# A change to a kernel

A Trainium2 kernel in raw Bass. Each change is traced through the code before it is run; then its result is given, and at the end why.

## The inputs

From the reference program:

~~~python
kernel_name = 'mk_recurrent_d2_jaxref_r8_57fc0e'
~~~

The reference program's inputs, by name, type and shape:

~~~text
L0_attn_hidden_states: float32 [16, 512, 128]
L0_attn_q_proj_w: float32 [128, 128]
L0_attn_k_proj_w: float32 [128, 128]
L0_attn_v_proj_w: float32 [128, 128]
L0_attn_b_proj_w: float32 [4, 128]
L0_attn_q_conv_w: float32 [128, 4]
L0_attn_k_conv_w: float32 [128, 4]
L0_attn_v_conv_w: float32 [128, 4]
L0_attn_fir_short_w: float32 [4, 32, 5]
L0_attn_fir_long_w: float32 [4, 32, 64]
L0_attn_fuse_w1: float32 [128, 144]
L0_attn_fuse_b1: float32 [128]
L0_attn_fuse_w2: float32 [4, 128]
L0_attn_fuse_b2: float32 [4]
L0_attn_logit_temp: float32 [1]
L0_attn_res_scale_short: float32 [1]
L0_attn_res_scale_long: float32 [1]
L0_attn_o_norm_w: float32 [32]
L0_attn_o_proj_w: float32 [128, 128]
L0_ffn_router_w: float32 [32, 128]
L0_ffn_router_bias: float32 [32]
L0_ffn_gate_w: float32 [32, 128, 128]
L0_ffn_up_w: float32 [32, 128, 128]
L0_ffn_down_w: float32 [32, 128, 128]
L0_ffn_sgate_w: float32 [512, 128]
L0_ffn_sup_w: float32 [512, 128]
L0_ffn_sdown_w: float32 [128, 512]
L1_attn_x_r: float32 [1, 1, 128]
L1_attn_x_w: float32 [1, 1, 128]
L1_attn_x_k: float32 [1, 1, 128]
L1_attn_x_v: float32 [1, 1, 128]
L1_attn_x_a: float32 [1, 1, 128]
L1_attn_x_g: float32 [1, 1, 128]
L1_attn_W_r: float32 [128, 128]
L1_attn_W_w: float32 [128, 128]
L1_attn_W_k: float32 [128, 128]
L1_attn_W_v: float32 [128, 128]
L1_attn_W_a: float32 [128, 128]
L1_attn_W_g: float32 [128, 128]
L1_attn_W_out: float32 [128, 128]
L1_attn_b_out: float32 [128]
L1_attn_gn_w: float32 [128]
L1_attn_gn_b: float32 [128]
L1_ffn_w1_w: float32 [512, 128]
L1_ffn_w1_s: float32 [512]
L1_ffn_w2_w: float32 [512, 128]
L1_ffn_w2_s: float32 [512]
L1_ffn_h1_w: float32 [512, 512]
L1_ffn_h1_s: float32 [512]
L1_ffn_h2_w: float32 [512, 512]
L1_ffn_h2_s: float32 [512]
L1_ffn_w3_w: float32 [128, 512]
L1_ffn_w3_s: float32 [128]
~~~

## The kernel

This version passes the check below. Parts that the changes do not touch are left out, as marked.

~~~python
import numpy as np
import concourse.bass as bass
from concourse import mybir
from contextlib import ExitStack
P = 128
B, L, D = 16, 512, 128
NT = L // P
H = 4
DH = D // H
CH = 32
NCH = L // CH
HT = H * NT
E, TOPK = 32, 4
ES = 4
EA = E + ES
KS, KL, KC = 5, 64, 4
NST = 16
FF = 4
LEVELS = 5
LN_EPS, RMS_EPS, GN_EPS = 1e-5, 1e-5, 0.00064
FILL = {"start": "eeeee", "tok0": "e", "tok": "eeeee", "norm": "eeeee", "L": "ee", "L3": "eee", "A": "eee", "inv": "eeeee", "uw": "meeeem",
        "au": "eeeem", "fir": "eeeeee", "st": "eeem", "hid": "eee", "lgT": "e", "lgt": "eee", "front1": "eee", "front2": "eeeee"}
for _l in range(1, LEVELS):
    for _part, _units in (("a", "e"), ("b", "ee"), ("c", "ee"), ("d", "e")):
        FILL[f"lv{_l}{_part}"] = _units
FILL.update({'au': 'eeeee', 'fir': 'eemeee'})
for _c in range(NCH):
    FILL[f"sc{_c}a"] = "m" if _c < 15 else "e"
    FILL[f"sc{_c}b"] = "e"
UNITS = 3 * EA + 1
SCAN_TAPS = [0,0,0,0,0,1,1,7,7,7,4,4,1,3,1,1]
STEPS = 19
FILL["oT"] = "e" * (UNITS - sum(f.count("e") for f in FILL.values()))
assert sum(f.count("e") for f in FILL.values()) == UNITS
assert sum(f.count("m") for f in FILL.values()) == STEPS
DVE_LINKS = 192
COLS = {}
_at = 0
for _n, _w in (("qc", KC), ("kc", KC), ("vc", KC), ("fs", KS), ("fl", KL), ("b1", 1), ("mix", 6), ("gnw", 1), ("gnb", 1),
               ("s1", FF), ("s2", FF), ("hs1", FF), ("hs2", FF), ("temp", 1), ("rss", 1), ("rsl", 1), ("b2", 4),
               ("onorm", 1), ("rbias", E), ("bout", D), ("w3s", D), ("w2T", CH)):
    COLS[_n] = (_at, _at + _w)
    _at += _w
NCOL = _at
CONS = {}
_at = 0
for _n, _w in (("ident", P), ("bd", P), ("avg", P), ("strict", P), ("causal", P), ("eye", CH), ("lvl0", CH), ("lvlT", (LEVELS - 1) * CH)):
    CONS[_n] = (_at, _at + _w)
    _at += _w
NCON = _at
WNAMES = ["wq", "wk", "wv", "w1x", "wo", "Wr", "Ww", "Wk", "Wv", "Wa", "Wg", "Wout"]
def build(nc, x, small, cons, wsq, wrb, w1s, moe_g, moe_u, moe_d, f1, f2, h1w, h2w, w3, out):
    f32 = mybir.dt.float32
    ACT = mybir.ActivationFunctionType
    ALU = mybir.AluOpType
    X = mybir.AxisListType.X
    x_v = x.rearrange("b (t p) d -> b p t d", p=P)
    out_v = out.rearrange("b (t p) d -> b p t d", p=P)
    ctx = ExitStack()
    with ctx:
        def sb(name, shape):
            return ctx.enter_context(nc.sbuf_tensor(name, shape, f32))
        def sem(name):
            return ctx.enter_context(nc.semaphore(name))
        sm = sb("sm", [P, NCOL])
        cn = sb("cn", [P, NCON])
        wm = sb("wm", [P, len(WNAMES), D])
        wrb_sb = sb("wrb_sb", [P, E + H])
        w1s_sb = sb("w1s_sb", [NST * H, H, P])
        eg = sb("eg", [P, EA, P])
        eu = sb("eu", [P, EA, P])
        ed = sb("ed", [P, EA, P])
        f1_sb = sb("f1_sb", [P, FF, P])
        f2_sb = sb("f2_sb", [P, FF, P])
        h1_sb = sb("h1_sb", [P, FF, FF * P])
        h2_sb = sb("h2_sb", [P, FF, FF * P])
        w3_sb = sb("w3_sb", [P, FF, D])
        def col(name, j=0, w=1):
            a, b = COLS[name]
            return sm[:, a + j:a + j + w]
        def con(name):
            a, b = CONS[name]
            return cn[:, a:b]
        def weight(name):
            return wm[:, WNAMES.index(name), :]
        ident = con("ident")
        xin = sb("xin", [P, L])
        xt = sb("xt", [P, L])
        xnT = sb("xnT", [P, L])
        vs = sb("vs", [P, L])
        Xi, ks, Yi = sb("Xi", [P, HT * CH]), sb("ks", [P, L]), sb("Yi", [P, HT * CH])
        vtok, qtok, ktok = sb("vtok", [P, L]), sb("qtok", [P, L]), sb("ktok", [P, L])
        vb, kb = sb("vb", [P, L]), sb("kb", [P, L])
        WQ = sb("WQ", [P, NCH, 2 * CH])
        knT, kbT = sb("knT", [P, L]), sb("kbT", [P, L])
        LT, Tbd = sb("LT", [P, HT, P]), sb("Tbd", [P, HT, P])
        U, uadj = sb("U", [P, L]), sb("uadj", [P, L])
        Sbd = sb("Sbd", [P, P])
        fs, fl = sb("fs", [P, L]), sb("fl", [P, L])
        sg = [sb(f"sg{j}", [P, L]) for j in range(2)]
        hx = [sb(f"hx{j}", [P, L]) for j in range(2)]
        dt = sb("dt", [P, L])
        acc, accp = sb("acc", [P, L]), sb("accp", [P, L])
        x1 = sb("x1", [P, L])
        x2 = sb("x2", [P, L])
        quarter = lambda ap, c: ap[:, 4 * c:4 * c + 4, :].rearrange("p a b -> p (a b)")
        sq4 = [quarter(LT, c) for c in range(4)]
        yv, yq, yk = sq4[0], sq4[1], sq4[2]
        qs, xn, xnN, AT, dl, dq = Xi, knT, ks, Tbd, qtok, Yi
        lstok, lltok, gs = kb, vb, kbT
        hdn = [Xi, kbT, Yi, fs]
        WQf = WQ[:, :, :].rearrange("p c k -> p (c k)")
        pr = [WQf[:, 0:L], WQf[:, L:2 * L], fl[:, :], ktok[:, :]]
        o, osq, oT = U, fl, uadj
        statsT = ktok[0:NST * H, :]
        YT, ZT, auT, lgT = U, uadj, U, Xi
        xn1 = sb("xn1", [P, L])
        xn1p = sb("xn1p", [P, L + 4])
        mixd = [sb(f"mixd{j}", [P, L]) for j in range(6)]
        fh = [sb(f"fh{c}", [P, L]) for c in range(FF)]
        rg, dec, kt, al, gg, vv = (sb(n, [P, L]) for n in ("rg", "dec", "kt", "al", "gg", "vv"))
        dT, g1, g2, g2r = xn1, mixd[0:4], fh, rg
        uu, stt, mixed, cen, sqc, rvar, mg, s1 = vv, al, kt, al, vv, dec, mixd[4], mixd[5]
        bst = [sb(f"bst{j}", [P, NT, 6]) for j in range(2)]
        mv = [sb(f"mv{j}", [P, NT, 2]) for j in range(2)]
        vr = [sb(f"vr{j}", [P, NT]) for j in range(2)]
        rstd = [sb(f"rstd{j}", [P, NT]) for j in range(2)]
        lg = sb("lg", [P, NT, E])
        mx = sb("mx", [P, NT])
        sc = sb("sc", [P, NT, E + TOPK])
        ssum = sb("ssum", [P, NT])
        m8 = sb("m8", [P, NT, 8])
        m4 = sb("m4", [P, NT, 8])
        rep = sb("rep", [P, NT, E + TOPK])
        wsc = sb("wsc", [P, NT, E])
        beta = sb("beta", [P, NT, H])
        ss = sb("ss", [P, 2, HT])
        rn = sb("rn", [P, 2, HT])
        st_s, st_a, st_q = (sb(n, [P, NT, 4, H]) for n in ("st_s", "st_a", "st_q"))
        m2_c = sb("m2_c", [P, NT, 4 * H])
        stats = sb("stats", [P, NT, 4, 4, H])
        lgx = sb("lgx", [P, HT, 4])
        lmx = sb("lmx", [P, HT])
        fe = sb("fe", [P, HT, 4])
        fsum = sb("fsum", [P, HT])
        fw = sb("fw", [P, HT, 4])
        ms = sb("ms", [P, HT])
        rms = sb("rms", [P, HT])
        spare = sb("spare", [P, 2])
        unit = sb("unit", [P, 2])
        tmp1 = sb("tmp1", [P, 4])
        invt = sb("invt", [P, 1])
        b2t = sb("b2t", [P, 4])
        ps = ctx.enter_context(nc.psum_tensor("ps", [P, 8, L], f32))
        G, Ub, Db, M0, M1, C0, C1, C2 = range(8)
        def bank(b):
            return ps[:, b, :]
        def tile(ap, t):
            return ap[:, t * P:(t + 1) * P]
        def byhead(ap):
            return ap.rearrange("p (a d) -> p a d", d=DH)
        def tilehead(ap):
            return ap.rearrange("p (t h d) -> p t h d", h=H, d=DH)
        def flat(ap):
            return ap.rearrange("p t j h -> p t (j h)")
        def stat(s):
            return flat(stats[:, :, s, :, :])
        def on_vector(d):
            return d % 2 == 0
        s_w = sem("weights_loaded")
        s_moe = [sem(f"expert_weights_loaded{j}") for j in range(3)]
        s_l1 = sem("layer1_weights_loaded")
        unit_ready = sem("unit_ready")
        temp_ready, tbd_clear = sem("temp_ready"), sem("tbd_clear")
        x_loaded, x_copied, x1_ready, x2_ready, x2_stored = sem("x_loaded"), sem("x_copied"), sem("x1_ready"), sem("x2_ready"), sem("x2_stored")
        xnT_ready = sem("xnT_ready")
        vr0_ready, rstd0_ready, xn_ready, xT_ps, xnN_ready = sem("vr0_ready"), sem("rstd0_ready"), sem("xn_ready"), sem("xT_ps"), sem("xnN_ready")
        proj, tap, conv, silu = (sem(n) for n in ("proj", "tap", "conv", "silu"))
        tok_ps = {c: sem(f"tok_ps_{c}") for c in "vqk"}
        tok = {c: sem(f"tok_{c}") for c in "vqk"}
        rb_ps, rb_read, beta_ready, lgs_ready, ex_ready, wsc_ready = sem("rb_ps"), sem("rb_read"), sem("beta_ready"), sem("lgs_ready"), sem("ex_ready"), sem("wsc_ready")
        sq_ready = {c: sem(f"sq_{c}") for c in "qk"}
        ss_ready, rn_ready, qn_ready, kn_ready, kb_ready, vb_ready = (sem(n) for n in ("ss_ready", "rn_ready", "qn_ready", "kn_ready", "kb_ready", "vb_ready"))
        nT_ps = {c: sem(f"nT_ps_{c}") for c in "qkb"}
        nT = {c: sem(f"nT_{c}") for c in "qkb"}
        l_ps, lt_ready, a_ps, at_ready = sem("l_ps"), sem("lt_ready"), sem("a_ps"), sem("at_ready")
        xi_ready, tbd_ready = sem("xi_ready"), sem("tbd_ready")
        yT_ps, yT_ready, y_ps, y_ready, zT_ps, zT_ready, z_ps = (sem(n) for n in ("yT_ps", "yT_ready", "y_ps", "y_ready", "zT_ps", "zT_ready", "z_ps"))
        u_ps, wt_ps, u_ready, wt_ready, s0_ready = sem("u_ps"), sem("wt_ps"), sem("u_ready"), sem("wt_ready"), sem("s0_ready")
        ws_ps, uadj_ready, dq_ready = sem("ws_ps"), sem("uadj_ready"), sem("dq_ready")
        s_ps, s_ready = sem("s_ps"), sem("s_ready")
        auT_ps, auT_ready, au_ps, dl_ready = sem("auT_ps"), sem("auT_ready"), sem("au_ps"), sem("dl_ready")
        fir0 = sem("fir0")
        fs_ready, fl_ready, fsT_ps, flT_ps, ls_ready, ll_ready = (sem(n) for n in ("fs_ready", "fl_ready", "fsT_ps", "flT_ps", "ls_ready", "ll_ready"))
        sq4_ready = sem("sq4_ready")
        stq_ready, l2_ready, stats_ready, stT_ps, stT_ready = (sem(n) for n in ("stq_ready", "l2_ready", "stats_ready", "stT_ps", "stT_ready"))
        hid_ps, hdn_ready = sem("hid_ps"), sem("hdn_ready")
        lgT_ps, lgT_ready, lgt_ps, lgx_ready, fe_ready, fw_ready, p23_one, p23_ready, o_sum, osq_ready, ms_ready, rms_ready, on_ready, oT_ps, oT_ready, sp_ps = (
            sem(n) for n in ("lgT_ps", "lgT_ready", "lgt_ps", "lgx_ready", "fe_ready", "fw_ready", "p23_one", "p23_ready", "o_sum", "osq_ready", "ms_ready", "rms_ready", "on_ready", "oT_ps", "oT_ready", "sp_ps"))
        asum_one, gs_ready = sem("asum_one"), sem("gs_ready")
        g_ps, up_ps, d_ps, sg_ready, h_ready, dacc, dt_ready, pacc = (sem(n) for n in ("g_ps", "up_ps", "d_ps", "sg_ready", "h_ready", "dacc", "dt_ready", "pacc"))
        vr1_ready, rstd1_ready, xn1_ready, x1T_ps, x1T_ready = (sem(n) for n in ("vr1_ready", "rstd1_ready", "xn1_ready", "x1T_ps", "x1T_ready"))
        ffg_ps, ffu_ps, sgf_ready, fh_ready, h1_ps, g1_ready, h2_ps, g2_ready = (sem(n) for n in ("ffg_ps", "ffu_ps", "sgf_ready", "fh_ready", "h1_ps", "g1_ready", "h2_ps", "g2_ready"))
        mix_ready, pj_ps, pj_act = sem("mix_ready"), sem("pj_ps"), sem("pj_act")
        ak_ready, uu_ready, st_ready, mixed_ready, mu_ps, cen_ready, sqc_ready, var_ps, rvar_ready, rsd_ready, mn_ready, mg_ready, op_ps, w3_ps, g2r_ready, g2s_ready = (
            sem(n) for n in ("ak_ready", "uu_ready", "st_ready", "mixed_ready", "mu_ps", "cen_ready", "sqc_ready", "var_ps", "rvar_ready", "rsd_ready", "mn_ready", "mg_ready", "op_ps", "w3_ps", "g2r_ready", "g2s_ready"))
        sp_read, rows_ready = sem("sp_read"), sem("rows_ready")
        dve_link = sem("dve_link")
        block = ctx.enter_context(nc.Block())
        @block.sync
        def _(sp):
            xin_v = xin[:, :].rearrange("p (t d) -> p t d", d=D)
            x2_v = x2[:, :].rearrange("p (t d) -> p t d", d=D)
            sp.dma_start(xin_v, x_v[0]).then_inc(x_loaded, 16)
            for dst, src in ((sm[:, :], small), (cn[:, :], cons), (wm[:, :, :], wsq), (wrb_sb[:, :], wrb), (w1s_sb[:, :, :], w1s)):
                sp.dma_start(dst, src).then_inc(s_w, 16)
            for e0 in range(0, EA, 12):
                for dst, src in ((eg, moe_g), (eu, moe_u), (ed, moe_d)):
                    sp.dma_start(dst[:, e0:e0 + 12, :], src[:, e0:e0 + 12, :]).then_inc(s_moe[e0 // 12], 16)
            for dst, src in ((f1_sb, f1), (f2_sb, f2), (h1_sb, h1w), (h2_sb, h2w), (w3_sb, w3)):
                sp.dma_start(dst[:, :, :], src).then_inc(s_l1, 16)
# ... lines 222 to 233 left out
        def _(pe):
            mm = nc.tensor.matmul
            def transposes(b, src, done, w=P):
                for t in range(NT):
                    last = nc.tensor.transpose(ps[0:w, b, t * P:(t + 1) * P], src[:, t * w:(t + 1) * w], ident)
                last.then_inc(done, 1)
            def front_x(m):
                pe.wait_ge(xn_ready, m)
                transposes(M0, xn, xT_ps)
            def front_router(m):
                pe.wait_ge(xnN_ready, m)
                for t in range(NT):
                    last = mm(ps[:, M1, t * (E + H):(t + 1) * (E + H)], tile(xnN, t), wrb_sb[:, :], start=True, stop=True)
                last.then_inc(rb_ps, 1)
            def front_proj(m):
                pe.wait_ge(rb_read, m)
                for c, b, w in (("v", C1, "wv"), ("q", M0, "wq"), ("k", M1, "wk")):
                    mm(bank(b), weight(w), xnN[:, :], start=True, stop=True).then_inc(proj, 1)
            def layer1_step(k, i, n):
                x1T = xn1p[:, 4:4 + L]
                def hidden(b, w_sb, src, c, done):
                    for kk in range(FF):
                        last = mm(bank(b), w_sb[:, kk, c * P:(c + 1) * P], src[kk][:, :], start=(kk == 0), stop=(kk == FF - 1))
                    last.then_inc(done, 1)
# ... lines 258 to 317 left out
            with pe.Fori(0, B) as i:
# ... lines 319 to 323 left out
                def expert_unit(k):
                    e, kind = divmod(k, 3)
                    if kind == 0 and e < EA:
                        if e % 12 == 0:
                            pe.wait_ge(s_moe[e // 12], 16 * 3)
# ... lines 329 to 345 left out
                def fill(name):
                    for c in FILL[name]:
                        if c == "e":
                            expert_unit(at[c])
                        else:
                            layer1_step(at[c], i, n)
                        at[c] += 1
# ... lines 353 to 410 left out
                pe.wait_ge(wt_ready, n)
                for c in range(NCH):
                    t, g = divmod(c, NT)
                    r = slice(CH * g, CH * g + CH)
                    if c == 0:
                        pe.wait_ge(s0_ready, n)
                    else:
                        pe.wait_ge(s_ready, i * (NCH - 1) + c)
                    if c >= 2:
                        pe.wait_ge(dq_ready, i * NCH + c - 1)
                    half = slice(2 * CH * (c % 2), 2 * CH * (c % 2) + 2 * CH)
                    mm(ps[half, C0, 0:P], WQ[:, c, :], Sbd[:, :], start=True, stop=True).then_inc(ws_ps, 1)
                    fill(f"sc{c}a")
                    if c % 4 == 1:
                        h = c // 4
# ... lines 426 to 430 left out
                        last.then_inc(a_ps, 1)
                    if c < NCH - 1:
                        pe.wait_ge(uadj_ready, i * NCH + c + 1)
                        mm(ps[:, C1, 0:P], tile(ktok, t)[r, :], tile(uadj, t)[r, :], start=(c == 0), stop=True, skip_group_check=True).then_inc(s_ps, 1)
                    fill(f"sc{c}b")
                pe.wait_ge(uadj_ready, i * NCH + NCH)
                pe.wait_ge(at_ready, i * H + H)
                for h in range(H):
# ... lines 439 to 442 left out
                pe.wait_ge(fs_ready, n)
                pe.wait_ge(dq_ready, i * NCH + NCH)
                transposes(C0, fs, fsT_ps)
                pe.wait_ge(fl_ready, n)
# ... lines 447 to 451 left out
                HB = (C0, C1, C2, C0)
# ... lines 453 to 492 left out
        def _(act):
            f = nc.scalar.activation
            def front(m):
                act.wait_ge(xT_ps, m)
                f(xnN[:, :], bank(M0), ACT.Copy).then_inc(xnN_ready, 1)
            def own_xnT(m):
                act.wait_ge(xnN_ready, m)
                f(xnT[:, :], xnN[:, :], ACT.Copy).then_inc(xnT_ready, 1)
            def front_taps(m):
                for c, b, w, y in (("v", C1, "vc", yv), ("q", M0, "qc", yq), ("k", M1, "kc", yk)):
                    act.wait_ge(proj, m * 3 - 2 + "vqk".index(c))
                    f(y[:, :], bank(b), ACT.Copy, scale=col(w, KC - 1)).then_inc(tap, 1)
            def front_router(m):
                act.wait_ge(lgs_ready, m)
                f(sc[:, :, 0:E], lg[:, :, :], ACT.Exp).then_inc(ex_ready, 1)
                f(beta[:, :, :], ps[:, M1, 0:NT * (E + H)].rearrange("p (t c) -> p t c", t=NT)[:, :, E:E + H], ACT.Exp, scale=-1.0).then_inc(rb_read, 1)
            def layer1_step(k, i, n):
# ... lines 510 to 535 left out
            def layer1_rsd(n):
                act.wait_ge(rvar_ready, n)
                f(rvar[:, :], rvar[:, :], ACT.Sqrt).then_inc(rsd_ready, 1)
# ... lines 539 to 549 left out
            with act.Fori(0, B) as i:
# ... lines 551 to 555 left out
                def expert_unit(k):
                    e, kind = divmod(k, 3)
                    if kind == 0 and e < EA:
                        act.wait_ge(g_ps, ie + e + 1)
                        f(sg[e % 2][:, :], bank(G), ACT.Silu).then_inc(sg_ready, 1)
                    elif kind == 2 and e > 0 or k == UNITS - 1:
                        d = e - 1
                        if on_vector(d):
# ... lines 564 to 573 left out
                def fill(name):
                    for c in FILL[name]:
                        if c == "e":
                            expert_unit(at[c])
                        else:
                            layer1_step(at[c], i, n)
                        at[c] += 1
                def copy(dst, b, src_ready, done):
                    act.wait_ge(src_ready, n)
                    f(dst[:, 0:L], bank(b), ACT.Copy).then_inc(done, 1)
# ... lines 584 to 622 left out
                fill("uw")
                for c in range(NCH):
                    t, g = divmod(c, NT)
                    act.wait_ge(ws_ps, i * NCH + c + 1)
                    qrow = 2 * CH * (c % 2) + CH
                    f(dq[CH * g:CH * g + CH, t * P:(t + 1) * P], ps[qrow:qrow + CH, C0, 0:P], ACT.Copy).then_inc(dq_ready, 1)
                    fill(f"sc{c}a")
                    fill(f"sc{c}b")
                    if c == NCH - 2:
                        layer1_rsd(n)
                copy(auT, C2, auT_ps, auT_ready)
# ... lines 634 to 667 left out
        def _(dve):
# ... lines 669 to 671 left out
            def link(ins):
                links[0] += 1
                ins.then_inc(dve_link, 1)
                dve.wait_ge(dve_link, links[1] + links[0])
            def end_links():
                assert links[0] < DVE_LINKS, links[0]
                dve.engine_nop().then_inc(dve_link, DVE_LINKS - links[0])
                links[0] = 0
            def over(ap, shape):
                return ap.unsqueeze(2).to_broadcast(shape)
            def norm_stats(src, j, vr_ready):
                for t in range(NT):
                    last = v.bn_stats(bst[j][:, t, :], tile(src, t))
                link(last)
                v.memset(spare[:, 0:1], 0.0)
                for t in range(NT):
                    last = v.bn_aggr(mv[j][:, t, :], bst[j][:, t, :])
                link(last)
                ts(vr[j][:, :], mv[j][:, :, 1], LN_EPS, None, ALU.add).then_inc(vr_ready, 1)
            def norm_apply(src, dst, j, rstd_ready, m, done):
                dve.wait_ge(rstd_ready, m)
                for t in range(NT):
                    last = ts(tile(dst, t), tile(src, t), mv[j][:, t, 0:1], rstd[j][:, t:t + 1], ALU.subtract, ALU.mult)
                last.then_inc(done, 1)
            def front_logits(m):
                dve.wait_ge(rb_ps, m)
                lgp = ps[:, M1, 0:NT * (E + H)].rearrange("p (t c) -> p t c", t=NT)[:, :, 0:E]
                link(tt(lg[:, :, :], lgp, col("rbias", 0, E).unsqueeze(1).to_broadcast([P, NT, E]), ALU.add))
                link(v.tensor_reduce(mx[:, :], lg[:, :, :], X, ALU.max))
                tt(lg[:, :, :], lg[:, :, :], over(mx[:, :], [P, NT, E]), ALU.subtract).then_inc(lgs_ready, 1)
            CONVS = [(lag, c) for lag in range(1, KC) for c in "vqk"]
            def front_conv(m, a, units):
                if a == 0:
                    dve.wait_ge(tap, m * 3)
                for lag, c in CONVS[a * len(CONVS) // units:(a + 1) * len(CONVS) // units]:
                    b, w, y = {"v": (C1, "vc", yv), "q": (M0, "qc", yq), "k": (M1, "kc", yk)}[c]
                    ins = stt_(y[:, lag:L], ps[:, b, 0:L - lag], col(w, KC - 1 - lag), y[:, lag:L], ALU.mult, ALU.add)
                    if lag == KC - 1:
                        ins.then_inc(conv, 1)
                    elif c == "k":
                        link(ins)
            def front_topk(m):
# ... lines 714 to 716 left out
                v.reciprocal(beta[:, :, :], beta[:, :, :]).then_inc(beta_ready, 1)
                link(v.tensor_reduce(ssum[:, :], sc[:, :, 0:E], X, ALU.add))
                link(v.reciprocal(ssum[:, :], ssum[:, :]))
                link(tt(sc[:, :, 0:E], sc[:, :, 0:E], over(ssum[:, :], [P, NT, E]), ALU.mult))
                v.memset(spare[:, 1:2], 0.0)
                for t in range(NT):
                    last = v.max(m8[:, t, :], sc[:, t, 0:E])
                link(last)
                v.tensor_copy(m4[:, :, 0:TOPK], m8[:, :, 0:TOPK])
# ... lines 726 to 728 left out
                for t in range(NT):
                    last = v.match_replace(rep[:, t, :], m4[:, t, :], sc[:, t, :], -2.0)
                link(last)
                link(tt(rep[:, :, 0:E], rep[:, :, 0:E], sc[:, :, 0:E], ALU.not_equal))
                link(tt(wsc[:, :, :], rep[:, :, 0:E], sc[:, :, 0:E], ALU.mult))
                tt(wsc[:, :, :], wsc[:, :, :], over(mx[:, :], [P, NT, E]), ALU.mult).then_inc(wsc_ready, 1)
            def mix(js):
                for j in js:
                    stt_(mixd[j][:, :], dT[:, :], col("mix", j), xn1p[:, 4:4 + L], ALU.mult, ALU.add).then_inc(mix_ready, 1)
            def recip(t):
                return v.reciprocal(tile(rvar, t), tile(rvar, t))
            def layer1_groupnorm(n):
                dve.wait_ge(rsd_ready, n)
                link(tt(cen[:, :], cen[:, :], rvar[:, :], ALU.mult))
                ts(cen[:, :], cen[:, :], col("gnw"), col("gnb"), ALU.mult, ALU.add).then_inc(mn_ready, 1)
            def layer1_late(k, i, n):
                if k == 0:
                    norm_apply(x1, xn1, 1, rstd1_ready, n, xn1_ready)
                elif k == 15:
                    recip(1)
                elif k == 16:
                    recip(3).then_inc(rvar_ready, 1)
                elif 2 <= k <= 5:
                    c = k - 2
                    dve.wait_ge(sgf_ready, i * FF + c + 1)
                    dve.wait_ge(ffu_ps, i * FF + c + 1)
                    stt_(fh[c][:, :], bank(M1), col("s2", c), fh[c][:, :], ALU.mult, ALU.mult).then_inc(fh_ready, 1)
                    mix(((1,), (2, 3), (4,), (5,))[c])
            def layer1_step(k, i, n):
# ... lines 758 to 768 left out
                elif k == 13:
                    dve.wait_ge(mu_ps, n)
                    tt(cen[:, :], mixed[:, :], bank(M0), ALU.subtract).then_inc(cen_ready, 1)
                elif k == 15:
                    dve.wait_ge(var_ps, n)
                    link(ts(rvar[:, :], bank(M0), GN_EPS, None, ALU.add))
                    recip(0)
                elif k == 16:
                    recip(2)
                elif k == 17:
                    dve.wait_ge(w3_ps, n)
                    tt(g2r[:, :].rearrange(rows, d=D), bank(M1).rearrange(rows, d=D),
                       col("w3s", 0, D).unsqueeze(1).to_broadcast([P, NT, D]), ALU.mult).then_inc(g2r_ready, 1)
                elif k == 18:
                    dve.wait_ge(op_ps, n)
                    link(tt(s1[:, :].rearrange(rows, d=D), bank(M0).rearrange(rows, d=D),
                            col("bout", 0, D).unsqueeze(1).to_broadcast([P, NT, D]), ALU.add))
                    dve.wait_ge(g2s_ready, n)
                    link(tt(s1[:, :], s1[:, :], g2r[:, :], ALU.mult))
                    dve.wait_ge(x2_stored, 16 * n)
                    tt(x2[:, :], x1[:, :], s1[:, :], ALU.add).then_inc(x2_ready, 1)
            v.memset(sc[:, :, E:E + TOPK], -1.0)
            v.memset(m4[:, :, TOPK:8], -1.0)
            v.memset(xn1p[:, 0:4], 0.0)
            v.memset(spare[:, :], 0.0).then_inc(sp_read, 1)
            v.memset(x1[:, :], 0.0).then_inc(x1_ready, 1)
            v.memset(unit[:, 0:1], 0.0).then_inc(x2_stored, 32)
            v.memset(unit[:, 1:2], -0.5).then_inc(unit_ready, 1)
            dve.wait_ge(s_w, 16 * 5)
            dve.wait_ge(temp_ready, 4)
            tt(tmp1[:, 0:1], tmp1[:, 2:3], tmp1[:, 3:4], ALU.add).then_inc(temp_ready, 1)
            dve.wait_ge(temp_ready, 5)
            ts(tmp1[:, 1:2], tmp1[:, 0:1], 0.0001, None, ALU.add).then_inc(temp_ready, 1)
            dve.wait_ge(temp_ready, 6)
            v.reciprocal(invt[:, :], tmp1[:, 1:2]).then_inc(temp_ready, 1)
            dve.wait_ge(temp_ready, 7)
            ts(b2t[:, :], col("b2", 0, 4), invt[:, :], None, ALU.mult).then_inc(temp_ready, 1)
            dve.wait_ge(temp_ready, 8)
            dve.wait_ge(x_loaded, 16)
            norm_stats(xin, 0, vr0_ready)
            norm_apply(xin, xn, 0, rstd0_ready, 1, xn_ready)
            front_logits(1)
            front_conv(1, 0, 1)
            end_links()
            with dve.Fori(0, B) as i:
                n = dve.snap(i + 1)
                n2 = dve.snap(i + 2)
                ie = dve.snap(i * EA)
                iq = dve.snap(i * (EA // 2))
                links[1] = dve.snap(n * DVE_LINKS)
                at = {"e": 0, "m": 0}
                taps = [("l", j) for j in range(1, KL)]
                for j in range(1, KS):
                    taps.insert(2 * j, ("s", j))
                tap_at = [0]
                def expert_unit(k):
                    e, kind = divmod(k, 3)
                    if kind == 1 and e < EA:
                        dve.wait_ge(sg_ready, ie + e + 1)
                        dve.wait_ge(up_ps, ie + e + 1)
                        tt(hx[e % 2][:, :], bank(Ub), sg[e % 2][:, :], ALU.mult).then_inc(h_ready, 1)
                    elif kind == 2 and e > 0 or k == UNITS - 1:
                        d = e - 1
                        if not on_vector(d):
                            return
                        dve.wait_ge(d_ps, ie + d + 1)
                        if d:
                            dve.wait_ge(dacc, iq + d // 2)
                        else:
                            dve.wait_ge(wsc_ready, n)
                        for t in range(NT):
                            s = wsc[:, t, d:d + 1] if d < E else 1.0
                            if d == 0:
                                last = ts(tile(acc, t), tile(bank(Db), t), s, None, ALU.mult)
                            else:
                                last = stt_(tile(acc, t), tile(bank(Db), t), s, tile(acc, t), ALU.mult, ALU.add)
                        last.then_inc(dacc, 1)
                def fir(m):
                    for _ in range(m):
                        if tap_at[0] == len(taps):
                            return
                        kind, lag = taps[tap_at[0]]
                        y, w, last_tap, done = (fs, "fs", KS - 1, fs_ready) if kind == "s" else (fl, "fl", KL - 1, fl_ready)
                        if tap_at[0] == 0:
                            dve.wait_ge(fir0, i * 2 + 2)
                        tap_at[0] += 1
                        ins = stt_(y[:, lag:L], vs[:, 0:L - lag], col(w, last_tap - lag), y[:, lag:L], ALU.mult, ALU.add)
                        if lag == last_tap:
                            ins.then_inc(done, 1)
                        else:
                            link(ins)
                def fill(name, taps_per_unit=0.0, between=None):
                    for u, c in enumerate(FILL[name]):
                        if between is not None:
                            between(u)
                        if c == "e":
                            expert_unit(at[c])
                        else:
                            layer1_step(at[c], i, n)
                        at[c] += 1
                        fir(int((u + 1) * taps_per_unit) - int(u * taps_per_unit))
                fill("start")
                front_topk(n)
                fill("tok0")
                for j, c in enumerate("qk"):
                    dve.wait_ge(sq_ready[c], n)
                    last = v.tensor_reduce(ss[:, j, :], byhead(sq4[1 + j]), X, ALU.add)
                link(last)
                v.reciprocal(ss[:, :, :], ss[:, :, :]).then_inc(ss_ready, 1)
                fill("tok")
                for c in "qk":
                    dve.wait_ge(tok[c], n)
                dve.wait_ge(rn_ready, n)
                for j, (buf, done) in enumerate(((qtok, qn_ready), (ktok, kn_ready))):
                    tt(byhead(buf[:, :]), byhead(buf[:, :]), over(rn[:, j, :], [P, HT, DH]), ALU.mult).then_inc(done, 1)
                fill("norm", 1.0)
                def lower(h):
                    dve.wait_ge(l_ps, i * H + h + 1)
                    tt(LT[:, h * NT:(h + 1) * NT, :], bank((C0, C1, C2, C0)[h]).rearrange("p (t s) -> p t s", t=NT),
                       con("strict").unsqueeze(1).to_broadcast([P, NT, P]), ALU.mult).then_inc(lt_ready, 1)
                for h in (0, 1, 2):
                    lower(h)
                fill("L", 1.0)
                lower(3)
                chunks = "p (a j) -> p a j"
                def masked(dst, src, name, l):
                    a = CONS[name][0] + l * CH
                    return tt(dst.rearrange(chunks, j=CH), src.rearrange(chunks, j=CH),
                              cn[:, a:a + CH].unsqueeze(1).to_broadcast([P, HT, CH]), ALU.mult)
                def transposed(l, c):
                    if c >= P // CH:
                        return
                    if c == 0:
                        dve.wait_ge(xi_ready, i * LEVELS + l)
                    r = slice(CH * c, CH * c + CH)
                    v.transpose(Tbd[r, :, CH * c:CH * c + CH], Xi[r, :].rearrange(chunks, j=CH)).then_inc(tbd_ready, 1)
                dve.wait_ge(tbd_clear, 1)
                dve.wait_ge(lt_ready, i * H + H)
                def rows_of_l(c):
                    if c < P // CH:
                        r = slice(CH * c, CH * c + CH)
                        v.transpose(Yi[r, :].rearrange(chunks, j=CH), LT[r, :, CH * c:CH * c + CH]).then_inc(rows_ready, 1)
                fill("L3", 0.0, rows_of_l)
                for c in range(len(FILL["L3"]), P // CH):
                    rows_of_l(c)
                dve.wait_ge(rows_ready, (i + 1) * (P // CH))
                link(masked(Yi[:, :], Yi[:, :], "lvl0", 0))
                tt(Xi[:, :].rearrange(chunks, j=CH), con("eye").unsqueeze(1).to_broadcast([P, HT, CH]),
                   Yi[:, :].rearrange(chunks, j=CH), ALU.subtract).then_inc(xi_ready, 1)
                fill("A", 1.0)
                for l in range(1, LEVELS):
                    done = 0
                    for part in "abc":
                        fill(f"lv{l}{part}", 1.0 if part == "c" else 0.0, lambda u: transposed(l, done + u))
                        done += len(FILL[f"lv{l}{part}"])
                    for c in range(done, P // CH):
                        transposed(l, c)
                    dve.wait_ge(zT_ps, i * (LEVELS - 1) + l)
                    masked(ZT[:, :], bank(C0), "lvlT", l - 1).then_inc(zT_ready, 1)
                    fill(f"lv{l}d")
                    dve.wait_ge(z_ps, i * (LEVELS - 1) + l)
                    tt(Xi[:, :], Xi[:, :], bank(C2), ALU.subtract).then_inc(xi_ready, 1)
                fill("inv", 0.0, lambda u: u < P // CH and transposed(LEVELS, u))
                fill("uw", 0.0, lambda u: u == 2 and layer1_late(0, i, n))
                srcs = (lstok, lltok, dl, vtok)
                def branch_stat(j, kind):
                    if kind == 0:
                        if j < 2:
                            dve.wait_ge((ls_ready, ll_ready)[j], n)
                        v.tensor_reduce(st_s[:, :, j, :], tilehead(srcs[j][:, :]), X, ALU.add)
                    elif kind == 1:
                        v.tensor_reduce(st_a[:, :, j, :], tilehead(srcs[j][:, :]), X, ALU.add, apply_absolute_value=True)
                    else:
                        dve.wait_ge(sq4_ready, i * 4 + (3, 2, 0, 1).index(j) + 1)
                        v.tensor_reduce(st_q[:, :, j, :], tilehead(sq4[j]), X, ALU.add).then_inc(stq_ready, 1)
                def branch_stats(js, a, units):
                    todo = [(j, kind) for j in js for kind in range(3)]
                    for j, kind in todo[a * len(todo) // units:(a + 1) * len(todo) // units]:
                        branch_stat(j, kind)
                dve.wait_ge(u_ready, n)
                for c in range(NCH):
                    t, g = divmod(c, NT)
                    r = slice(CH * g, CH * g + CH)
                    wrow = 2 * CH * (c % 2)
                    dve.wait_ge(ws_ps, i * NCH + c + 1)
                    tt(tile(uadj, t)[r, :], tile(U, t)[r, :], ps[wrow:wrow + CH, C0, 0:P], ALU.subtract).then_inc(uadj_ready, 1)
                    fill(f"sc{c}a", SCAN_TAPS[c])
                    if c < NCH - 1:
                        dve.wait_ge(s_ps, i * (NCH - 1) + c + 1)
                        tt(Sbd[:, :], ps[:, C1, 0:P], con("bd"), ALU.mult).then_inc(s_ready, 1)
                    if FILL[f"sc{c}a"] == "m" and c < NCH - 1:
                        layer1_late(at["m"] - 1, i, n)
                    if c % 4 == 1:
                        h = c // 4
                        dve.wait_ge(a_ps, i * H + h + 1)
                        tt(AT[:, h * NT:(h + 1) * NT, :], bank(C2).rearrange("p (t s) -> p t s", t=NT),
                           con("causal").unsqueeze(1).to_broadcast([P, NT, P]), ALU.mult).then_inc(at_ready, 1)
                    fill(f"sc{c}b", 0.0 if c < 3 else 1.0)
                    if c == 7:
                        branch_stats((3,), 0, 1)
                    if c == 14:
                        norm_apply(xin, xn, 0, rstd0_ready, n2, xn_ready)
                    if c == 8:
                        dve.wait_ge(x_loaded, 16 * n2)
                        norm_stats(xin, 0, vr0_ready)
                layer1_groupnorm(n)
                fir(len(taps))
                dve.wait_ge(au_ps, n)
                dve.wait_ge(dq_ready, i * NCH + NCH)
                tt(dl[:, :], bank(C2), dq[:, :], ALU.add).then_inc(dl_ready, 1)
                dve.wait_ge(dl_ready, n)
                units = len(FILL["au"]) + len(FILL["fir"])
                fill("au", 0.0, lambda u: branch_stats((2, 0, 1), u, units))
                fill("fir", 0.0, lambda u: branch_stats((2, 0, 1), u + len(FILL["au"]), units))
                dve.wait_ge(stq_ready, i * 4 + 4)
                link(ts(stat(0), flat(st_s[:, :, :, :]), 1.0 / DH, None, ALU.mult))
                link(tt(m2_c[:, :, :], stat(0), stat(0), ALU.mult))
                stt_(stat(1), flat(st_q[:, :, :, :]), 1.0 / DH, m2_c[:, :, :], ALU.mult, ALU.subtract)
                ts(stat(2), flat(st_a[:, :, :, :]), 1.0 / DH, None, ALU.mult).then_inc(stats_ready, 1)
                fill("st")
                fill("hid")
                fill("lgT")
                front_logits(n2)
                dve.wait_ge(lgt_ps, n)
                link(stt_(lgx[:, :, :], bank(C2).rearrange("p (a k) -> p a k", k=CH)[:, :, 0:4], invt[:, :],
                          b2t[:, :].unsqueeze(1).to_broadcast([P, HT, 4]), ALU.mult, ALU.add))
                link(v.tensor_reduce(lmx[:, :], lgx[:, :, :], X, ALU.max))
                tt(lgx[:, :, :], lgx[:, :, :], over(lmx[:, :], [P, HT, 4]), ALU.subtract).then_inc(lgx_ready, 1)
                fill("lgt")
                dve.wait_ge(fe_ready, n)
                link(v.tensor_reduce(fsum[:, :], fe[:, :, :], X, ALU.add))
                link(v.reciprocal(fsum[:, :], fsum[:, :]))
                link(tt(fw[:, :, :], fe[:, :, :], over(fsum[:, :], [P, HT, 4]), ALU.mult))
                ts(fw[:, :, 0], fw[:, :, 0], col("rss"), None, ALU.add)
                ts(fw[:, :, 1], fw[:, :, 1], col("rsl"), None, ALU.add).then_inc(fw_ready, 1)
                dve.wait_ge(fw_ready, n)
                for j in (0, 1):
                    last = tt(byhead(pr[j]), byhead(srcs[j][:, :]), over(fw[:, :, j], [P, HT, DH]), ALU.mult)
                link(last)
                link(tt(o[:, :], pr[0], pr[1], ALU.add))
                dve.wait_ge(p23_ready, n)
                tt(o[:, :], o[:, :], pr[2], ALU.add).then_inc(o_sum, 1)
                fill("front1")
                early = len(FILL["front2"])
                conv_units = early + len(FILL["oT"])
                dve.wait_ge(osq_ready, n)
                link(v.tensor_reduce(ms[:, :], byhead(osq[:, :]), X, ALU.add))
                ts(ms[:, :], ms[:, :], 1.0 / DH, RMS_EPS, ALU.mult, ALU.add).then_inc(ms_ready, 1)
                fill("front2", 0.0, lambda u: front_conv(n2, u, conv_units))
                dve.wait_ge(rms_ready, n)
                tt(byhead(o[:, :]), byhead(o[:, :]), over(rms[:, :], [P, HT, DH]), ALU.mult).then_inc(on_ready, 1)
                fill("oT", 0.0, lambda u: front_conv(n2, early + u, conv_units))
                dve.wait_ge(sp_ps, n)
                dve.wait_ge(gs_ready, n)
                tt(x1[:, :], bank(C2), gs[:, :], ALU.mult).then_inc(sp_read, 1)
                end_links()
            links[1] = (B + 1) * DVE_LINKS
            for k in range(STEPS):
                layer1_step(k, B, B + 1)
                layer1_late(k, B, B + 1)
                if k == 16:
                    layer1_groupnorm(B + 1)
        @block.gpsimd
        def _(pool):
            g = nc.gpsimd
            tt = g.tensor_tensor
            g.memset(Tbd[:, :, :], 0.0).then_inc(tbd_clear, 1)
            def rsqrt(dst, src):
                return tt(dst, src, unit[:, 1:2].to_broadcast(list(dst.shape)), ALU.pow)
            def layer1_step(k, i, n):
                if k == 0:
                    pool.wait_ge(vr1_ready, n)
                    rsqrt(rstd[1][:, :], vr[1][:, :]).then_inc(rstd1_ready, 1)
                elif k == 9:
                    pool.wait_ge(pj_act, i * 6 + 5)
                    tt(kt[:, :], al[:, :], kt[:, :], ALU.mult).then_inc(ak_ready, 1)
                    pool.wait_ge(ak_ready, n)
                    tt(uu[:, :], kt[:, :], vv[:, :], ALU.mult).then_inc(uu_ready, 1)
                elif k == 11:
                    pool.wait_ge(st_ready, n)
                    tt(mixed[:, :], rg[:, :], stt[:, :], ALU.mult).then_inc(mixed_ready, 1)
            def layer1_gate(i, n):
                pool.wait_ge(mn_ready, n)
                pool.wait_ge(pj_act, i * 6 + 6)
                tt(mg[:, :], cen[:, :], gg[:, :], ALU.mult).then_inc(mg_ready, 1)
            pool.wait_ge(s_w, 16 * 5)
            pool.wait_ge(unit_ready, 1)
            pool.wait_ge(vr0_ready, 1)
            rsqrt(rstd[0][:, :], vr[0][:, :]).then_inc(rstd0_ready, 1)
            with pool.Fori(0, B) as i:
                n = pool.snap(i + 1)
                n2 = pool.snap(i + 2)
                iq = pool.snap(i * (EA // 2))
                at = {"e": 0, "m": 0}
                def expert_unit(k):
                    e, kind = divmod(k, 3)
                    if kind == 2 and e > 0 or k == UNITS - 1:
                        d = e - 1
                        if on_vector(d):
                            return
                        if d < EA - 1:
                            pool.wait_ge(dt_ready, iq + d // 2 + 1)
                        if d == 1:
                            tt(accp[:, :], dt[:, :], unit[:, 0:1].to_broadcast([P, L]), ALU.add).then_inc(pacc, 1)
                        else:
                            pool.wait_ge(pacc, iq + d // 2)
                            if d == EA - 1:
                                pool.wait_ge(dacc, iq + EA // 2)
                                tt(accp[:, :], accp[:, :], acc[:, :], ALU.add).then_inc(asum_one, 1)
                                pool.wait_ge(asum_one, n)
                                pool.wait_ge(dt_ready, iq + EA // 2)
                            last = tt(accp[:, :], accp[:, :], dt[:, :], ALU.add)
                            last.then_inc(pacc, 1)
                def fill(name):
                    for c in FILL[name]:
                        if c == "e":
                            expert_unit(at[c])
                        else:
                            layer1_step(at[c], i, n)
                        at[c] += 1
                def per_head(dst, src, scale, done):
                    tt(byhead(dst[:, :]), byhead(src[:, :]), scale.unsqueeze(2).to_broadcast([P, HT, DH]), ALU.mult).then_inc(done, 1)
                betas = beta[:, :, :].rearrange("p t h -> p (t h)")
                fill("start")
                pool.wait_ge(beta_ready, n)
                pool.wait_ge(tok["v"], n)
                per_head(vb, vtok, betas, vb_ready)
                fill("tok0")
                fill("tok")
                pool.wait_ge(kn_ready, n)
                per_head(kb, ktok, betas, kb_ready)
                g.memset(Sbd[:, :], 0.0).then_inc(s0_ready, 1)
                for name in ["norm", "L", "L3", "A"] + [f"lv{l}{part}" for l in range(1, LEVELS) for part in "abcd"] + ["inv"]:
                    fill(name)
                squares = lambda j, src: tt(sq4[j], src[:, :], src[:, :], ALU.mult).then_inc(sq4_ready, 1)
                pool.wait_ge(yT_ps, (i + 1) * (LEVELS - 1))
                squares(3, vtok)
                fill("uw")
                for c in range(NCH):
                    fill(f"sc{c}a")
                    fill(f"sc{c}b")
                    if c == 12:
                        pool.wait_ge(vr0_ready, n2)
                        rsqrt(rstd[0][:, :], vr[0][:, :]).then_inc(rstd0_ready, 1)
                layer1_gate(i, n)
                for j, src, ready in ((2, dl, dl_ready), (0, lstok, ls_ready), (1, lltok, ll_ready)):
                    pool.wait_ge(ready, n)
                    squares(j, src)
                fill("au")
                fill("fir")
                fill("st")
                fill("hid")
                fill("lgT")
                fill("lgt")
                pool.wait_ge(fw_ready, n)
                for j, src in ((2, dl), (3, vtok)):
                    last = tt(byhead(pr[j]), byhead(src[:, :]), fw[:, :, j].unsqueeze(2).to_broadcast([P, HT, DH]), ALU.mult)
                last.then_inc(p23_one, 1)
                pool.wait_ge(p23_one, n)
                tt(pr[2], pr[2], pr[3], ALU.add).then_inc(p23_ready, 1)
                pool.wait_ge(o_sum, n)
                tt(osq[:, :], o[:, :], o[:, :], ALU.mult).then_inc(osq_ready, 1)
                fill("front1")
                pool.wait_ge(ms_ready, n)
                rsqrt(rms[:, :], ms[:, :]).then_inc(rms_ready, 1)
                fill("front2")
                fill("oT")
                pool.wait_ge(sp_read, n2)
                pool.wait_ge(x_copied, n)
                tt(x1[:, :], x1[:, :], xt[:, :], ALU.add).then_inc(x1_ready, 1)
            for k in range(STEPS):
                layer1_step(k, B, B + 1)
                if k == 16:
                    layer1_gate(B, B + 1)
def constants():
    p = np.arange(P)
    same = p[:, None] // CH == p[None, :] // CH
    c = np.zeros((P, NCON), np.float32)
    def put(name, a):
        c[:, CONS[name][0]:CONS[name][1]] = a
    put("ident", np.eye(P))
# ... lines 1150 to 1159 left out
def kernel(**inputs):
# ... lines 1161 to 1164 left out
    def rows(vec, n=P):
        return np.broadcast_to(vec.reshape(1, -1), (n, vec.size))
    small = np.zeros((P, NCOL), np.float32)
    for name, val in (("qc", l0("q_conv_w")), ("kc", l0("k_conv_w")), ("vc", l0("v_conv_w")), ("fs", l0("fir_short_w").reshape(D, KS)),
# ... lines 1169 to 1174 left out
                      ("b2", rows(l0("fuse_b2"))), ("onorm", np.tile(l0("o_norm_w"), H).reshape(D, 1)), ("rbias", rows(ff0("router_bias"))),
# ... lines 1176 to 1200 left out
    args = [nc.dram_tensor(k, v.shape, mybir.dt.float32, kind="ExternalInput").ap() for k, v in arrays.items()]
    args.append(nc.dram_tensor("out", (B, L, D), mybir.dt.float32, kind="ExternalOutput").ap())
# ... lines 1203 to 1206 left out
~~~

## The check

Each version is built for the chip and then run in the instruction-level simulator with its race detector on. The run must end, and the outputs must be finite and agree with the reference within bounds. A version can fail by a data race, a semaphore race, a deadlock, NaN or inf, wrong values, a read of memory that it has not written, or a refusal by the build. The simulator fills memory that was never written with NaN and refuses most reads of bytes that still belong to an earlier tile. The race detector takes semaphore waits and drains, with what follows from them, as order. Queue order serves between TensorE's matmuls and transposes, except in the row-tile case below; on another engine it does not order a compute instruction's write after an earlier compute instruction's read, whatever the distance. It also counts as data races, when nothing orders them, two engines on one PSUM bank and 32-partition quadrant, reads included; two matmuls from different row tiles of one tiling mode into one bank and quadrant; and two Pool instructions in which different Q7 cores both read or both write the same 16 partitions, the cores being counted from each operand's start partition. A wait on an engine's compute instruction covers its earlier compute instructions. Most reads of SBUF or PSUM bytes last written under another tensor's name are refused, padding included.

## Change 1, to the kernel above

~~~diff
--- before.py
+++ after.py
@@ -27,8 +27,9 @@
 for _c in range(NCH):
     FILL[f"sc{_c}a"] = "m" if _c < 15 else "e"
     FILL[f"sc{_c}b"] = "e"
+FILL.update({"sc14a":"me"})
 UNITS = 3 * EA + 1
-SCAN_TAPS = [0,0,0,0,0,1,1,7,7,7,4,4,1,3,1,1]
+SCAN_TAPS = [0,0,0,0,0,1,1,7,5,7,4,3,1,3,3,1]
 STEPS = 19
 FILL["oT"] = "e" * (UNITS - sum(f.count("e") for f in FILL.values()))
 assert sum(f.count("e") for f in FILL.values()) == UNITS
@@ -956,7 +957,7 @@
                     if c < NCH - 1:
                         dve.wait_ge(s_ps, i * (NCH - 1) + c + 1)
                         tt(Sbd[:, :], ps[:, C1, 0:P], con("bd"), ALU.mult).then_inc(s_ready, 1)
-                    if FILL[f"sc{c}a"] == "m" and c < NCH - 1:
+                    if "m" in FILL[f"sc{c}a"] and c < NCH - 1:
                         layer1_late(at["m"] - 1, i, n)
                     if c % 4 == 1:
                         h = c // 4
~~~

### Trace

1. Hunks in order.
 - `FILL.update({"sc14a":"me"})`: one more "e" in slot sc14a on every engine. `FILL["oT"]` is computed after it.
 - `SCAN_TAPS`: c=8 goes 7→5, c=11 goes 4→3, c=14 goes 1→3. The values are FIR taps per unit on DVE; buffers `fs`, `fl`, `vs`; semaphores `dve_link`, `fs_ready`, `fl_ready`.
 - The guard of `layer1_late` in the scan becomes `"m" in FILL[...]`: `rvar`, `rvar_ready`.

2. Build asserts. UNITS = 3*36+1 = 109. The "e" count without oT: fixed entries 61, levels 4*6 = 24, scan 17, total 102, so oT was 7. Now it is 103 and oT is 6. "m": uw 2, scan 15, fir 1, st 1 = 19 = STEPS. Both asserts hold.

3. Guard. For c=14, `at["m"]` is 17 after the fill (steps 0 and 1 in uw, step c+2 in sc{c}a), so `layer1_late(16)` runs `recip(3).then_inc(rvar_ready, 1)`. The old test would have skipped "me"; the new one keeps it. sc15a is "e" and c=15 is excluded. ACT's `layer1_rsd` waits for exactly this increment, so it is still met once per trip.

4. Which unit moves? Units before sc14a: 53 through inv, 4 in uw, 14 in sc0b..sc13b, so k=71: e=23, kind 2, d=22. On DVE this waits `d_ps` at ie+23 and `dacc` at iq+11, then adds into `acc`. Pool returns on `on_vector(22)`. The ACT and PE bodies are partly left out.

5. Could DVE deadlock, with this wait now ahead of `Sbd` and `recip(3)`? PE's order at c=14 is the `ws_ps` matmul, fill sc14a (step 16, unit 71), then `uadj_ready`, then the `s_ps` matmul. DVE issues `uadj` before its fill. `h_ready` for expert 22 came from DVE unit 67 in sc10b. PE step 16 is unseen, but it already preceded the `s_ps` matmul that DVE awaits before `recip(3)`, so it cannot need `recip(3)`. ACT runs sc14a and sc14b before `layer1_rsd`. No cycle appears in the printed lines.

6. Later units shift one slot earlier on all four engines together. sc14b is unit 72 (e=24, kind 0; PE waits `s_moe[2]`), sc15a is 73 (`hx[0]`, behind `sg_ready` and `up_ps`), sc15b is 74 (d=23, not DVE). Unit 108 still lies in oT, before the end of the trip. `wsc` for the next image is written only in the next `front_topk`, later than all its DVE readers.

7. Tap count. taps = 63+4 = 67. Used before the scan: norm 5, L 2, A 3, levels 8 = 18. After c=7: 32. After c=8: 38, c=9: 46, c=10: 51, c=11: 55, c=12: 57, c=13: 61. c=14 has two units of 3, reaching 67: the final tap carries `fl_ready` in the second unit. sc14b, sc15a, sc15b and `fir(len(taps))` do nothing. Formerly 66 were used after c=14 and the last came in sc15a. Each non-final tap still goes through `link`, so the in-place chain on `fl` is ordered, and tap order is unchanged. Links stay at 65 for the FIR, so `end_links` sees the same total.

8. Did some DVE access depend on the links lost after sc14a? The following writes are `Sbd` (behind `s_ps`, after PE consumed the previous `s_ready`), `rvar` tile 3 (its `ts` was linked in step 15), `knT` as `xn` (behind `rstd0_ready`, with PE's reads behind `a_ps`), `uadj` rows 96..127 of tile 3 (disjoint), `hx[0]`, then `cen` behind `rsd_ready`. `dl` follows `au_ps`, and `dl_ready` is waited. None rests on a FIR link.

9. `acc` in unit 71: the previous writer is d=20, whose fourth tile carries the `dacc` increment, reached by the iq+11 wait. This orders both the read and the rewrite. `Db` follows `d_ps`.

10. oT's length feeds `conv_units` = 5+6 = 11. Slices `a*9//11` are 0,0,1,...,8,9: all 9 convolutions are covered, and the last call takes index 8, k at lag 3. It uses buffer `yk`, increments `conv`, and sits behind the k link of lag 2 (index 5). Order and link count (2) are unchanged.

11. Earlier `fl_ready`: PE waits for it after the scan at value n; one increment per trip, none ambiguous. `fl` is next written through `pr[2]` by Pool after `fw_ready`, later on DVE. The epilogue uses `STEPS` directly and is untouched.

12. Weighing: no fault was found. The riskiest new access is the `acc` update of unit 71 in sc14a, closed by `dve.wait_ge(dacc, iq + d // 2)` and `d_ps`. Remaining doubt lies in the left-out PE and ACT bodies. The forecast is that the version passes.

Verdict before the run: it passes the check (chance of passing: 91 in 100).

### Result

The version passed the check.

## Why change 1 passed

A near version deadlocked:

~~~text
DeadlockException: Deadlock detected!
simulate(): machine quiescent with 31 timeline(s) still parked — deadlock:
  core 0 I-1047: parked on SemWait { wait: SyncWait { sync_type: semaphore, id: 169, ant_name: Some("dq_ready"), wait_mode: sem_ge_reg, wait_value: None, wait_reg: Some("PE_tmp_1025") }, receive_overhead_ns: 29 }
  core 0 I-1781: parked on SemWait { wait: SyncWait { sync_type: semaphore, id: 241, ant_name: Some("rvar_ready"), wait_mode: sem_ge_reg, wait_value: None, wait_reg: Some("Activation_tmp_1431") }, receive_overhead_ns: 8 }
[cut]
~~~

From that version to this one:

~~~diff
--- before.py
+++ after.py
@@ -958,5 +958,5 @@
                         dve.wait_ge(s_ps, i * (NCH - 1) + c + 1)
                         tt(Sbd[:, :], ps[:, C1, 0:P], con("bd"), ALU.mult).then_inc(s_ready, 1)
-                    if FILL[f"sc{c}a"] == "m" and c < NCH - 1:
+                    if "m" in FILL[f"sc{c}a"] and c < NCH - 1:
                         layer1_late(at["m"] - 1, i, n)
                     if c % 4 == 1:
~~~

The easiest break was the guard before `layer1_late`. With `"sc14a":"me"` in `FILL`, the old test `FILL[f"sc{c}a"] == "m"` is false at c=14. `layer1_late(16)`, which holds `recip(3).then_inc(rvar_ready, 1)`, would then be skipped. Inside the loop this is the only increment of `rvar_ready`. `"m" in FILL[f"sc{c}a"]` keeps it: `at["m"]` is 17 after the fill, so the call gets 16.

The near version differs by that line alone. Its message shows the Activation wait I-1781 on `rvar_ready`, which is `act.wait_ge(rvar_ready, n)` in `layer1_rsd`, called when `c == NCH - 2`. ACT therefore never issues the c=15 `dq` copy. I-1047, the PE wait on `dq_ready`, is then likely `pe.wait_ge(dq_ready, i * NCH + NCH)`, because PE's waits in the scan reach only c - 1 = 14. The message prints no wait values, and the trip is likely the first.

The rule comes from the code: a wait whose count grows with the trip needs its increment issued on every trip. The moved unit, the faster FIR taps and the shorter `oT` are closed by `d_ps` and `dacc`, by `link`, and by the slice formula of `front_conv`, which still covers all 9 convolutions.

The trace in hindsight. The forecast was right. Step 3 decided it: it computed argument 16 at c=14, saw that the old test would skip "me", and named ACT's `layer1_rsd` as the waiter, which is the near version's parked wait. Recounts agree: 103 "e" outside `oT`, 19 "m", unit 71 with d=22, 67 taps used after c=14, 11 convolution units. Step 5 rested partly on the left-out PE and ACT bodies, inferring from order that PE's step 16 needs no `recip(3)`; step 8 also leaned on unprinted PE reads of `knT`. The pass settles both doubts for the simulator only; no chip run is shown.

To carry over. When a schedule string gains a unit, search for every test that compares that string whole, and check that each semaphore increment behind such a test is still issued once per trip for its waiter.
